# A change to a kernel

A Trainium2 kernel in Tile for eight cores. Each change is traced through the code before it is run; then its result is given, and at the end why.

## The inputs

From the reference program:

~~~python
kernel_name = 'mk_adj_resnorm_d1_adj_r2_3157d2'
~~~

The reference program's inputs, by name, type and shape, before any split over the cores:

~~~text
x: bfloat16 [64, 128, 512]
adj: bfloat16 [64, 128, 128]
L0_gnn_n2e_q_w: bfloat16 [512, 512]
L0_gnn_n2e_q_b: bfloat16 [512]
L0_gnn_n2e_k_w: bfloat16 [512, 512]
L0_gnn_n2e_k_b: bfloat16 [512]
L0_gnn_n2e_v_w: bfloat16 [512, 512]
L0_gnn_n2e_v_b: bfloat16 [512]
L0_gnn_e2n_q_w: bfloat16 [512, 512]
L0_gnn_e2n_q_b: bfloat16 [512]
L0_gnn_e2n_k_w: bfloat16 [512, 512]
L0_gnn_e2n_k_b: bfloat16 [512]
L0_gnn_e2n_v_w: bfloat16 [512, 512]
L0_gnn_e2n_v_b: bfloat16 [512]
L0_gnn_norm1_g: bfloat16 [512]
L0_gnn_norm1_b: bfloat16 [512]
L0_gnn_norm2_g: bfloat16 [512]
L0_gnn_norm2_b: bfloat16 [512]
L0_gnn_norm3_g: bfloat16 [512]
L0_gnn_norm3_b: bfloat16 [512]
L0_gnn_ffn_w1: bfloat16 [2048, 512]
L0_gnn_ffn_b1: bfloat16 [2048]
L0_gnn_ffn_w2: bfloat16 [512, 2048]
L0_gnn_ffn_b2: bfloat16 [512]
~~~

## The kernel

This version passes the check below.

~~~python
from contextlib import ExitStack
from concourse import mybir
from concourse.libnrt import (
    TRN2_NUM_CORES_PER_NODE as NODE,
    PhysicalAddress,
    get_dma_mask_from_physical,
    logical_to_physical_core_id,
)
from concourse.masks import make_identity
BF = mybir.dt.bfloat16
F32 = mybir.dt.float32
ALU = mybir.AluOpType
ACT = mybir.ActivationFunctionType
NG = 8
PG = 2
NP = NG // PG
P = 128
T = PG * P
D = 512
H = 8
MASK = -1.0e30
EPS = 1e-5
PRE = "L0_gnn_"
def input_shard_spec():
    spec = {
        "x": (("core_a", "core_b", "hbm"), None, None),
        "adj": (("core_a", "core_b", "hbm"), None, None),
    }
    for w in ("n2e_v_w", "e2n_q_w", "e2n_k_w", "e2n_v_w", "ffn_w1", "ffn_w2"):
        spec[PRE + w] = (("core_a", "core_b"), "hbm")
    return spec
def bc_mid(ap, n):
    return ap.unsqueeze(1).to_broadcast([ap.shape[0], n, ap.shape[1]])
def route(logical, src_rank, dst_rank, node_id_4):
    base = logical - logical % 8
    me = logical_to_physical_core_id(base + src_rank, node_id_4)
    peer = logical_to_physical_core_id(base + dst_rank, node_id_4)
    pa = PhysicalAddress.from_phys(peer)
    return pa.pnc, pa.rid, get_dma_mask_from_physical(me, peer)
def arms_count():
    every = [[route(k, k % 8, 0, par) for k in range(NODE) if k % 8] for par in (0, 1)]
    return NODE if every[0] == every[1] else 4 * NODE
BIAS = {'av': 1, 'st': 1, 'q1': 0, 'nt': -1, 's0': -20, 'eT': 0, 'z': -3, 'rs': -10, 'v2': 0, 'nfT': 0, 'f1': 1, 'xtb': -20, 'y': 5, 'o': 3, 'b': 1, 'hT': -5, 'rc': -1, 'nf': -20, 'xT': -20, 'nfb': -5, 'f2': 0, 'pr': 3, 'n': 10, 'm0': 1, 'mv': -5, 'xs': 0, 'k1': -5, 'q2': -5, 'v1': -1, 'k2': 0, 'r': -3, 'pt': 1, 'pts': 0, 'm1': 1}
def kind_of(t):
    k = t.writes[0] if t.writes else None
    if isinstance(k, tuple):
        if isinstance(k[0], tuple):
            return "b" if k[1] == "b" else k[1]
        return k[2] if len(k) == 3 and isinstance(k[2], str) else k[0]
    return None
class Task:
    __slots__ = ("costs", "fn", "reads", "writes", "prio", "dma", "stage", "deps", "start", "end", "eng", "left", "users", "table", "ready")
class Plan:
    HOP = 0.12
    def __init__(self, pools, reserve):
        self.free = {k: list(v) for k, v in pools.items()}
        self.reserve = reserve
        self.tasks, self.writers, self.need, self.nuse, self.where = [], {}, {}, {}, {}
        self.readers = {}
    def buf(self, key, pool, n=1):
        self.need[key] = (pool, n)
        self.nuse[key] = 0
        return key
    def add(self, costs, fn, r=(), w=(), prio=0, dma=None, after=(), table=None, ready=0.0):
        t = Task()
        t.costs, t.fn, t.reads, t.writes, t.dma, t.table, t.ready = costs, fn, tuple(r), tuple(w), dma, table, ready
        t.stage = prio
        t.prio = (prio + BIAS.get(kind_of(t), 0), len(self.tasks))
        t.deps = set(after)
        for k in t.reads:
            t.deps.update(self.writers.get(k, ()))
        for k in t.writes:
            if k in t.reads:
                t.deps.update(self.readers.get(k, ()))
        t.deps.discard(t)
        for k in t.reads:
            self.readers.setdefault(k, []).append(t)
        for k in t.writes:
            self.writers.setdefault(k, []).append(t)
        for k in set(t.reads) | set(t.writes):
            if k in self.nuse:
                self.nuse[k] += 1
        t.start = t.end = t.eng = None
        self.tasks.append(t)
        return t
    def simulate(self):
        import heapq
        pending = sorted(self.tasks, key=lambda t: t.prio)
        users = {}
        for t in self.tasks:
            t.left = len(t.deps)
            for d in t.deps:
                users.setdefault(d, []).append(t)
        at = {t: t.ready for t in self.tasks}
        ready = [t for t in pending if t.left == 0]
        busy, order = {}, []
        dma_free, table, queues = 0.0, "exp", {}
        now, wake, release = 0.0, [0.0], []
        alloc = set()
        nuse = dict(self.nuse)
        done = 0
        stages = sorted({t.stage for t in self.tasks})
        count = {s: 0 for s in stages}
        for t in self.tasks:
            count[t.stage] += 1
        first = 0
        ticks = {}
        TICK, PHASE = 3.413, 1.69
        while done < len(self.tasks):
            if not wake:
                left = [t for t in self.tasks if t.start is None]
                raise RuntimeError(f"stuck: {[(t.prio, t.reads, t.writes) for t in left[:6]]} {[ (k, len(v)) for k, v in self.free.items()]}")
            now = heapq.heappop(wake)
            while release and release[0][0] <= now + 1e-9:
                _, _, t = heapq.heappop(release)
                for k in set(t.reads) | set(t.writes):
                    if k in nuse:
                        nuse[k] -= 1
                        if nuse[k] == 0:
                            self.free[self.need[k][0]].extend(self.where[k])
            again = True
            while again:
                again = False
                blocked = set()
                for t in ready:
                    if at[t] > now + 1e-9:
                        continue
                    engs = [(c, e) for e, c in t.costs.items() if busy.get(e, 0.0) <= now + 1e-9]
                    if not engs:
                        continue
                    want = {}
                    for k in t.writes:
                        if k in self.need and k not in alloc:
                            p, n = self.need[k]
                            want[p] = want.get(p, 0) + n
                    spare = {p: self.reserve(p, t.stage, self.stage_now) for p in want}
                    if any(len(self.free[p]) < n + spare[p] or p in blocked for p, n in want.items()):
                        if all(spare[p] == 0 for p in want):
                            blocked.update(want)
                        continue
                    c, e = min(engs)
                    if t.table and t.table != table:
                        c += 1.28
                        table = t.table
                    for k in t.writes:
                        if k in self.need and k not in alloc:
                            p, n = self.need[k]
                            self.where[k] = [self.free[p].pop(0) for _ in range(n)]
                            alloc.add(k)
                    if e == "PE":
                        k = int((now - PHASE) // TICK)
                        hot = ticks.get(k - 1, 0.0) >= 3060
                        rate = (2400 if ticks.get(k - 2, 0.0) < 3060 else 1950) if hot else 1200
                        cols = c * 1950
                        c = cols / rate
                        ticks[k] = ticks.get(k, 0.0) + cols
                    count[t.stage] -= 1
                    t.start, t.eng, t.end = now, e, now + c
                    fin = t.end
                    if t.dma:
                        if len(queues.setdefault(e, [])) >= 8:
                            t.end = max(t.end, queues[e][-8] + c)
                        dma_free = max(dma_free, t.end + t.dma[0]) + t.dma[1]
                        fin = dma_free + 0.9
                        queues[e].append(fin)
                    busy[e] = t.end
                    order.append(t)
                    done += 1
                    heapq.heappush(wake, t.end)
                    heapq.heappush(release, (t.end + self.HOP, len(order), t))
                    heapq.heappush(wake, t.end + self.HOP)
                    ready.remove(t)
                    for u in users.get(t, ()):
                        hop = 0.0 if e == "PE" and "PE" in u.costs else self.HOP
                        at[u] = max(at[u], fin + hop)
                        u.left -= 1
                        if u.left == 0:
                            ready.append(u)
                            heapq.heappush(wake, at[u])
                    ready.sort(key=lambda x: x.prio)
                    again = True
                    break
            while first < len(stages) - 1 and count[stages[first]] == 0:
                first += 1
            self.stage_now = stages[first]
        self.total = max(t.end for t in order)
        return order
    stage_now = 0
TABLES = [("A1", 5), ("A1", 7), ("A1", 6), ("A1", 0), ("A1", 2), ("A1", 3), ("A2", 2), ("A1", 1), ("A2", 1), ("A2", 0), ("A2", 3), ("A1", 4), ("A2", 6), ("F", 0), ("F", 1), ("A2", 7), ("A2", 4), ("A2", 5), ("F", 2), ("F", 3), ("F", 6), ("F", 7), ("F", 4), ("F", 5)]
def gates(exps, gelus):
    prev, cur, kind = [], [], None
    for name, n in TABLES:
        if (name == "F") != kind:
            prev, cur, kind = cur, [], name == "F"
        new = [t for (q, f), t in gelus.items() if 2 * q + f // 4 == n] if kind else [t for (w, g, par, h2), t in exps.items() if (w, g) == (name, n)]
        for t in new:
            t.deps.update(prev)
        cur = cur + new
def to_rank0(tc, cc, sems, first, srcs, recvs, slot, outs):
    nc = tc.nc
    for arm in tc.SwitchCoreId([mybir.EngineType.Pool, mybir.EngineType.SP], n=arms_count()):
        rank = arm.logical % 8
        logical = arm.logical % NODE
        if rank:
            pid, rid, mask = route(logical, rank, 0, arm.node_id_4)
            for sem, src, recv in zip(sems, srcs, recvs):
                cc.remote_dma(slot(recv, rank - 1), src, remote_sem=cc.sems[sem], pid=pid, routing_id=rid, dma_engine_mask=mask)
        else:
            if first:
                cc.wait_entry_barrier(synchronizes=[recvs[0]])
            total = sum(route(logical, r, 0, arm.node_id_4)[2].bit_count() for r in range(1, 8))
            for src, (own, rest) in zip(srcs, outs):
                nc.sync.dma_start(own, src)
            for sem, recv, (own, rest) in zip(sems, recvs, outs):
                cc.wait_inc(cc.sems[sem], total, acquire=[recv])
                nc.sync.dma_start(rest, recv)
STAGE = {("L1", 0): 4, ("L1", 3): 10, ("A1", 0): 20, ("L1", 2): 28, ("L2", 0): 31, ("A1", 3): 34, ("A1", 2): 39, ("L1", 1): 40, ("A1", 1): 41, ("L2", 1): 42, ("A2", 0): 52, ("A2", 1): 56, ("F", 0): 57, ("L2", 3): 58, ("L2", 2): 61, ("A2", 3): 65, ("F", 1): 71, ("A2", 2): 76, ("F", 3): 86, ("F", 2): 96}
ORDER = list(STAGE)
NSLOT = 46
EXP_HEADS = 4
def kernel(tc, ins, outs):
    nc = tc.nc
    out = outs[0]
    I = {k[len(PRE):]: v for k, v in ins.items() if k.startswith(PRE)}
    x_d, adj_d = ins["x"], ins["adj"]
    groups = [list(range(8))]
    lastp = [n // 2 for kind, n in TABLES if kind == "F"][-1]
    last2 = [lastp * PG + gl for gl in range(PG)]
    last_a2 = [n // PG for kind, n in TABLES if kind == "A2"][-1]
    te, ve, se, ge = nc.tensor, nc.vector, nc.scalar, nc.gpsimd
    es = ExitStack()
    es2 = ExitStack()
    const = es.enter_context(tc.tile_pool(name="const", bufs=1))
    psp = es.enter_context(tc.psum_pool(name="psp", bufs=1))
    banks = [psp.tile([P, 512], F32, name=f"bank{i}") for i in range(8)]
    slots = [const.tile([P, 1024], BF, name=f"slot{i}") for i in range(NSLOT)]
    ident = const.tile([P, P], BF, name="ident")
    neghalf = const.tile([P, 1], F32, name="neghalf")
    epscol = const.tile([P, 1], F32, name="epscol")
    sqpre = const.tile([P, 1], F32, name="sqpre")
    xs = const.tile([P, NG, D], BF, name="xs")
    nn = const.tile([P, NG, D], BF, name="nn")
    mb = const.tile([P, NG, P], BF, name="mb")
    mbT = const.tile([P, NG, P], BF, name="mbT")
    wqk = const.tile([P, 8, D], BF, name="wqk")
    wq, wk = wqk[:, 0:4, :], wqk[:, 4:8, :]
    recv = [const.tile([P, 8, 4 * P], BF, name=f"wg{i}") for i in range(2)]
    recv += [const.tile([P, 8, 8 * P], BF, name=f"wg{i}") for i in (2, 3)]
    vecs = const.tile([48, P], BF, name="vecs")
    bcol = const.tile([P, 48], F32, name="bcol")
    bcolb = const.tile([P, 48], BF, name="bcolb")
    rownames = ["n2e_v_b", "e2n_v_b", "norm2_g", "norm2_b", "ffn_b2", "norm3_g", "norm3_b"]
    rows = {v: const.tile([P, D], BF, name="row_" + v) for v in rownames}
    orecv = {g: nc.dram_tensor(f"orecv{g}", [7, P, D], BF) for g in range(NG) if g not in last2}
    orecv[last2[0]], orecv[last2[1]] = recv[0][:, 0:7, :], wqk[:, 0:7, :]
    out_t = out.rearrange("(r g) n d -> g n r d", g=NG)
    out_v = out.rearrange("(r g) n d -> g r n d", g=NG)
    vrow = {}
    vlist = ["n2e_q_b", "n2e_k_b", "e2n_q_b", "e2n_k_b", "norm1_g", "norm1_b", "norm2_g", "norm2_b"]
    for i, v in enumerate(vlist):
        vrow[v] = 4 * i
    def reserve(pool, stage, now):
        ahead = stage - now
        if pool == "S":
            return 0 if ahead < 20 else (8 if ahead < 40 else 12)
        return 0 if ahead < 10 else (2 if ahead < 20 else 3)
    plan = Plan({"S": slots, "B": banks}, reserve)
    where = plan.where
    def S(key, i=0):
        return where[key][i]
    def bank(key, i=0):
        return where[key][i]
    def f32(t):
        return t[:].bitcast(F32)
    def b16(t):
        return t[:].bitcast(BF)
    def add(costs, fn, **kw):
        return plan.add(costs, fn, **kw)
    def eng_copy(e, o, i):
        if e == "ACT":
            se.copy(o, i)
        else:
            ve.tensor_copy(o, i)
    st = 0
    def dma(o, i, lat, w, prio=0):
        add({"SP": 0.37}, lambda e: nc.sync.dma_start(o(), i), w=w, prio=prio, dma=(0.8, lat))
    def ident_fn(e):
        make_identity(nc, ident[:])
        ge.memset(neghalf[:], -0.5)
        ge.memset(epscol[:], EPS)
    add({"Pool": 2.2}, ident_fn, w=["ident"], prio=0)
    def xload(a, b, prio):
        dma(lambda: xs[:, a:b, :], x_d[a:b].rearrange("g n d -> n g d"), 0.39 * (b - a), [("xs", g) for g in range(a, b)], prio=prio)
    for k in ("natq", "natk"):
        plan.buf(k, "S", 2)
    plan.buf("adjs", "S")
    for k in ("nat4", "nat1", "nat2"):
        plan.buf(k, "S")
    wq_v = I["n2e_q_w"].rearrange("(h a p) d -> h p a d", h=2, p=P)
    wk_v = I["n2e_k_w"].rearrange("(h a p) d -> h p a d", h=2, p=P)
    def v3(t, a):
        return t[:].rearrange("p (a d) -> p a d", a=a)
    wn4 = ["n2e_v_w", "e2n_q_w", "e2n_k_w", "e2n_v_w"]
    xload(0, 1, 0)
    xload(1, 2, 0)
    dma(lambda: v3(S("natq", 0), 2), wq_v[0], 0.8, ["natq0", "natq"])
    dma(lambda: v3(S("natq", 1), 2), wq_v[1], 0.8, ["natq1", "natq"])
    for i, v in enumerate(vlist[:2]):
        dma(lambda i=i: vecs[4 * i:4 * i + 4, :], I[v].rearrange("(c p) -> c p", p=P), 0.01, ["vecs0"])
    dma(lambda: v3(S("natk", 0), 2), wk_v[0], 0.8, ["natk0", "natk"])
    for i in range(2):
        dma(lambda i=i: S("nat4")[:, i * 256:(i + 1) * 256], I[wn4[i]][:, :], 0.2, ["nat4a", "nat4"])
    dma(lambda: v3(S("natk", 1), 2), wk_v[1], 0.8, ["natk1", "natk"])
    dma(lambda: v3(S("adjs"), 8), adj_d.rearrange("g i j -> i g j"), 1.46, ["adjs"])
    xload(2, 4, 0)
    def load_row(v, prio, ready):
        add({"Pool": 0.6}, lambda e: ge.dma_start(rows[v][:], I[v][:].unsqueeze(0).to_broadcast([P, D])), w=["row_" + v], prio=prio, dma=(1.3, 0.4), ready=ready)
    load_row("n2e_v_b", 1, 6.0)
    for i in range(2, 4):
        dma(lambda i=i: S("nat4")[:, i * 256:(i + 1) * 256], I[wn4[i]][:, :], 0.2, ["nat4b", "nat4"])
    xload(4, 8, 0)
    for i, v in list(enumerate(vlist))[2:]:
        dma(lambda i=i: vecs[4 * i:4 * i + 4, :], I[v].rearrange("(c p) -> c p", p=P), 0.01, ["vecs"])
    dma(lambda: vecs[32:48, :], I["ffn_b1"].rearrange("(c p) -> c p", p=P), 0.02, ["vecs"])
    dma(lambda: v3(S("nat1"), 4), I["ffn_w1"].rearrange("(i p) c -> p i c", p=P), 0.8, ["nat1"])
    dma(lambda: S("nat2")[:], I["ffn_w2"][:, :], 0.8, ["nat2"])
    def tr8(srcs, dst, r, w, prio, key, split=False):
        n = len(srcs)
        plan.buf(key, "B")
        def pe(e):
            t = b16(bank(key))
            for i, s in enumerate(srcs):
                te.transpose(t[:, i * P:(i + 1) * P], s(), ident[:])
        add({"PE": 0.07 * n}, pe, r=list(r) + ["ident"], w=[key], prio=prio)
        add({"DVE": 0.6 if n == 8 else 0.33, "ACT": 0.9 if n == 8 else 0.48},
            lambda e: eng_copy(e, dst(), b16(bank(key))[:, 0:n * P].rearrange("p (c a k) -> p c a k", k=P, a=2) if split else
                               b16(bank(key))[:, 0:n * P].rearrange("p (a k) -> p a k", k=P)), r=[key], w=w, prio=prio)
    def x_transpose(p, prio):
        plan.buf(("xT", p), "S")
        for gl in range(PG):
            g = p * PG + gl
            tr8([lambda g=g, c=c: xs[:, g, c * P:(c + 1) * P] for c in range(4)],
                lambda p=p, gl=gl: v3(S(("xT", p)), 4)[:, :, gl * P:(gl + 1) * P], [("xs", g)], [("xT", p)], prio, ("xtb", g))
    def w_full(nat, dst, name, h, prio):
        tr8([lambda a=a, c=c: v3(S(nat, h), 2)[:, a, c * P:(c + 1) * P] for c in range(4) for a in range(2)],
            lambda: dst[:, :, h * 256:(h + 1) * 256].rearrange("p c (a k) -> p c a k", k=P), [f"{nat}{h}", nat], [f"{name}{h}"], prio, (name, "b", h), split=True)
    send = ["send0", "send1", "send2", "send3"]
    for s in send:
        plan.buf(s, "S")
    cc = [None]
    def gather(i, prio):
        def fn(e):
            inc = cc[0].remote_dma_broadcast_einops(recv[i][:], S(send[i])[:, 0:recv[i].shape[2]], remote_sem=cc[0].sems[i], repeat="R p f -> S p R f")
            cc[0].wait_inc(cc[0].sems[i], inc, acquire=[recv[i][:]])
        add({"Pool": 0.3}, fn, r=[send[i]], w=[f"wg{i}"], prio=prio, dma=(1.5, 2.9 if i < 2 else 5.8))
    plan.buf("warmb", "B")
    plan.buf("zero", "S")
    add({"DVE": 0.35}, lambda e: ve.memset(S("zero")[:, 0:512], 0.0), w=["zero"], prio=-5)
    def warm(e):
        for _ in range(6):
            te.matmul(bank("warmb")[:], S("zero")[:, 0:P], S("zero")[:, 0:512], start=True, stop=True)
    add({"PE": 1.58}, warm, r=["zero"], w=["warmb"], prio=-5)
    x_transpose(0, 0)
    w_full("natq", wq, "wq", 0, 0)
    w_full("natq", wq, "wq", 1, 1)
    w_full("natk", wk, "wk", 0, 1)
    w_full("natk", wk, "wk", 1, 2)
    tr8([lambda w=w, j=j: S("nat4")[:, w * 256 + j * P:w * 256 + (j + 1) * P] for w in (0, 1) for j in range(2)],
        lambda: v3(S("send0"), 8)[:, 0:4, :], ["nat4a"], ["send0"], -1, "s0b")
    gather(0, -1)
    tr8([lambda w=w, j=j: S("nat4")[:, w * 256 + j * P:w * 256 + (j + 1) * P] for w in (2, 3) for j in range(2)],
        lambda: v3(S("send1"), 8)[:, 0:4, :], ["nat4b"], ["send1"], 21, "s1b")
    gather(1, 21)
    tr8([lambda i=i, j=j: v3(S("nat1"), 4)[:, i, j * P:(j + 1) * P] for i in range(4) for j in range(2)],
        lambda: v3(S("send2"), 8), ["nat1"], ["send2"], 41, "s2b")
    gather(2, 41)
    tr8([lambda j=j: S("nat2")[:, j * P:(j + 1) * P] for j in range(8)],
        lambda: v3(S("send3"), 8), ["nat2"], ["send3"], 42, "s3b")
    gather(3, 42)
    for k in ("nat4a", "nat4b"):
        for t in plan.readers[k]:
            t.reads += ("nat4",)
            plan.nuse["nat4"] += 1
    def bcol_part(lo, hi, key, name, prio):
        plan.buf(("bt", lo), "B")
        add({"PE": 0.07}, lambda e: te.transpose(b16(bank(("bt", lo)))[:, 0:48], vecs[:], ident[0:48, 0:48]) if lo else
            te.transpose(b16(bank(("bt", lo)))[:, 0:8], vecs[0:8, :], ident[0:8, 0:8]), r=[key, "ident"], w=[("bt", lo)], prio=prio)
        def cp(e):
            ve.tensor_copy(bcol[:, lo:hi], b16(bank(("bt", lo)))[:, lo:hi])
            if lo:
                ve.tensor_copy(bcolb[:], b16(bank(("bt", lo)))[:, 0:48])
        add({"DVE": 0.2 if lo else 0.08}, cp, r=[("bt", lo)], w=[name], prio=prio)
    bcol_part(0, 8, "vecs0", "bcol0", 0)
    bcol_part(8, 48, "vecs", "bcol", 22)
    def mask_T(hf):
        key = ("mt", hf)
        plan.buf(key, "B")
        sl = slice(hf * 4, hf * 4 + 4)
        def pe(e):
            for g in range(4):
                te.transpose(b16(bank(key))[:, g * P:(g + 1) * P], v3(S("adjs"), 8)[:, hf * 4 + g, :], ident[:])
        add({"PE": 0.28}, pe, r=["adjs", "ident"], w=[key], prio=6)
        add({"DVE": 0.34}, lambda e: ve.tensor_scalar(mbT[:, sl, :], b16(bank(key))[:, 0:512].rearrange("p (a k) -> p a k", k=P), 0.0, MASK, ALU.is_le, ALU.mult),
            r=[key], w=[("mbT", hf)], prio=6)
    mask_T(0)
    mask_T(1)
    add({"Pool": 3.6}, lambda e: ge.tensor_scalar(mb[:], v3(S("adjs"), 8), 0.0, MASK, ALU.is_le, ALU.mult), r=["adjs"], w=["mb"], prio=25, ready=22.0)
    for i in (1, 2, 3):
        if i > 1:
            x_transpose(i, STAGE["L1", i] - 8)
        else:
            x_transpose(i, 8)
    for i, v in enumerate(rownames[1:]):
        load_row(v, 26, 18.0 + 2 * i)
    def wblk(w):
        return recv[(w - 1) // 2], ((w - 1) % 2) * 2
    def wT(w, c, a):
        if w == 0:
            return wq[:, c, a * P:(a + 1) * P]
        if w == -1:
            return wk[:, c, a * P:(a + 1) * P]
        r, o = wblk(w)
        blk = o + c % 2
        return r[:, 2 * a + c // 2, blk * P:(blk + 1) * P]
    def wTrow(w, c):
        r, o = wblk(w)
        blk = o + c % 2
        return r[:, c // 2::2, blk * P:(blk + 1) * P]
    def w1T(c, f):
        blk = (f % 4) * 2 + c % 2
        return recv[2][:, 2 * (f // 4) + c // 2, blk * P:(blk + 1) * P]
    def w2Trow(f):
        return recv[3][:, f // 8::2, (f % 8) * P:(f % 8 + 1) * P]
    WK = {0: "wq", -1: "wk", 1: "wg0", 2: "wg0", 3: "wg1s", 4: "wg1s"}
    plan.buf("fk", "B")
    plan.buf("fv", "B")
    plan.buf("betab", "S")
    kb0, g10, b10 = vrow["e2n_k_b"], vrow["norm1_g"], vrow["norm1_b"]
    def fold_k(e):
        for a in range(4):
            for c in range(4):
                te.matmul(bank("fk")[:, a:a + 1], wT(3, c, a), bcolb[:, b10 + c:b10 + c + 1], start=(c == 0), stop=(c == 3), skip_group_check=True)
    def fold_v(e):
        for c in range(4):
            te.matmul(bank("fv")[:].rearrange("p (a k) -> p a k", a=4), v3(S("betab"), 8)[:, c, :], wTrow(4, c), start=(c == 0), stop=(c == 3))
    def scale_w(e, c):
        w = recv[1][:, c // 2::2, :].rearrange("p s (w j k) -> p s w j k", w=2, j=2)[:, :, :, c % 2, :]
        ge.tensor_scalar(w, w, bcol[:, g10 + c:g10 + c + 1], None, ALU.mult)
    add({"Pool": 1.1}, lambda e: ge.tensor_copy(v3(S("betab"), 8)[:, 0:4, :], bcolb[:, b10:b10 + 4].unsqueeze(2).to_broadcast([P, 4, P])), r=["bcol"], w=["betab"], prio=30)
    tk = add({"PE": 0.38}, fold_k, r=["wg1", "bcol"], w=["fk"], prio=40)
    tv = add({"PE": 1.055}, fold_v, r=["wg1", "betab"], w=["fv"], prio=40)
    add({"DVE": 0.13}, lambda e: ve.tensor_tensor(bcol[:, kb0:kb0 + 4], bank("fk")[:, 0:4], bcol[:, kb0:kb0 + 4], ALU.add), r=["fk", "bcol"], w=["bcolk"], prio=40)
    add({"DVE": 0.605}, lambda e: ve.tensor_tensor(rows["e2n_v_b"][:], bank("fv")[:], rows["e2n_v_b"][:], ALU.add), r=["fv", "row_e2n_v_b"], w=["row2"], prio=40)
    for c in range(4):
        add({"Pool": 2.2}, lambda e, c=c: scale_w(e, c), r=["wg1", "bcol"], w=["wg1s"], prio=41, after=[tk, tv])
    def lin_T(w, bname, src, key, prio):
        b0 = vrow[bname]
        bk = "bcol0" if b0 < 8 else ("bcolk" if w == 3 else "bcol")
        plan.buf(key, "S")
        for a2 in range(2):
            pk = (key, "b", a2)
            plan.buf(pk, "B")
            def pe(e, a2=a2, pk=pk):
                pt = bank(pk)[:].rearrange("p (a t) -> p a t", a=2)
                for a1 in range(2):
                    a = a2 * 2 + a1
                    for c in range(4):
                        te.matmul(pt[:, a1, :], wT(w, c, a), v3(S(src), 4)[:, c, :], start=(c == 0), stop=(c == 3), skip_group_check=True)
            def ev(e, a2=a2, pk=pk):
                pt = bank(pk)[:].rearrange("p (a t) -> p a t", a=2)
                dst = v3(S(key), 4)
                for a1 in range(2):
                    a = a2 * 2 + a1
                    bias = bcol[:, b0 + a:b0 + a + 1]
                    if e == "ACT":
                        se.activation(dst[:, a, :], pt[:, a1, :], ACT.Identity, bias=bias)
                    else:
                        ve.tensor_scalar(dst[:, a, :], pt[:, a1, :], bias, None, ALU.add)
            add({"PE": 1.055}, pe, r=[src, WK[w] + (str(a2) if w <= 0 else "")], w=[pk], prio=prio)
            add({"ACT": 0.72, "DVE": 0.8}, ev, r=[pk, bk], w=[key], prio=prio)
    def lin_V(w, brow, src, key, prio):
        plan.buf(key, "S")
        for gl in range(PG):
            pk = (key, "b", gl)
            plan.buf(pk, "B")
            def pe(e, gl=gl, pk=pk):
                for c in range(4):
                    te.matmul(bank(pk)[:].rearrange("p (a k) -> p a k", a=4), v3(S(src), 4)[:, c, gl * P:(gl + 1) * P], wTrow(w, c), start=(c == 0), stop=(c == 3))
            add({"PE": 1.055}, pe, r=[src, WK[w]], w=[pk], prio=prio)
            add({"DVE": 0.605}, lambda e, gl=gl, pk=pk: ve.tensor_tensor(v3(S(key), 2)[:, gl, :], bank(pk)[:], rows[brow][:], ALU.add),
                r=[pk, "row2" if w == 4 else "row_" + brow], w=[key], prio=prio)
    def rstd_act(sm, key, prio):
        add({"ACT": 0.2}, lambda e: se.activation(sm[:, 8:9], sm[:, 7:8], ACT.Sqrt, bias=epscol[:]), r=[(key, "mv"), "sqrt"], w=[(key, "vv")], prio=prio, table="sqrt")
        add({"DVE": 0.07}, lambda e: ve.reciprocal(sm[:, 9:10], sm[:, 8:9]), r=[(key, "vv")], w=[(key, "rs")], prio=prio)
    def stats_tail(src, sk, sm, key, prio):
        add({"DVE": 0.6}, lambda e: ve.bn_stats(sm[:, 0:6], src()), r=[sk], w=[(key, "st")], prio=prio)
        add({"DVE": 0.075}, lambda e: ve.bn_aggr(sm[:, 6:8], sm[:, 0:6]), r=[(key, "st")], w=[(key, "mv")], prio=prio)
        rstd_act(sm, key, prio)
    def stats(src, sk, sm, key, prio):
        box = {}
        def g(e):
            ge.tensor_scalar(sm[:, 8:9], sm[:, 7:8], EPS, None, ALU.add)
            ge.tensor_tensor(sm[:, 9:10], sm[:, 8:9], neghalf[:], ALU.pow)
            if box.get("user") and box["user"].eng == "ACT":
                ge.tensor_scalar(sm[:, 10:11], sm[:, 6:7], sm[:, 9:10], -1.0, ALU.mult, ALU.mult)
        add({"DVE": 0.6}, lambda e: ve.bn_stats(sm[:, 0:6], src()), r=[sk], w=[(key, "st")], prio=prio)
        add({"DVE": 0.075}, lambda e: ve.bn_aggr(sm[:, 6:8], sm[:, 0:6]), r=[(key, "st")], w=[(key, "mv")], prio=prio)
        add({"Pool": 0.85}, g, r=[(key, "mv"), "ident"], w=[(key, "rs")], prio=prio)
        return box
    def normalize(e, o, i, sm):
        if e == "ACT":
            se.activation(o, i, ACT.Identity, bias=sm[:, 10:11], scale=sm[:, 9:10])
        else:
            ve.tensor_scalar(o, i, sm[:, 6:7], sm[:, 9:10], ALU.subtract, ALU.mult)
    exps = {}
    gelus = {}
    def attn(which, p, gl, q, k, v, mask, mk, dkey, prio):
        g = p * PG + gl
        tsl = slice(gl * P, (gl + 1) * P)
        K = lambda n: (which, g, n)
        sm = const.tile([P, 36], F32, name=f"sm_{which}_{g}")
        for par in range(2):
            plan.buf(K(f"s{par}"), "B")
            plan.buf(K(f"m{par}"), "S")
        plan.buf(K("pr"), "S")
        plan.buf(K("pt"), "B")
        plan.buf(K("pts"), "S")
        plan.buf(K("av"), "B")
        plan.buf(K("r"), "S")
        def f_s(e):
            kT, qT = v3(S(k), 4), v3(S(q), 4)
            for hh in range(4):
                for par in range(2):
                    sl = slice(par * 64, par * 64 + 64)
                    te.matmul(bank(K(f"s{par}"))[:, hh * P:(hh + 1) * P], qT[sl, hh, tsl], kT[sl, hh, tsl], start=True, stop=True, skip_group_check=True)
        add({"PE": 0.40}, f_s, r=[q, k], w=[K("s0"), K("s1")], prio=prio)
        for par in range(2):
            for h2 in range(0, 4, EXP_HEADS):
                hs = range(h2, h2 + EXP_HEADS)
                def f_m(e, par=par, hs=hs):
                    m = f32(S(K(f"m{par}")))
                    s = bank(K(f"s{par}"))
                    for hh in hs:
                        i = 2 * hh + par
                        ve.tensor_tensor_reduce(m[:, hh * P:(hh + 1) * P], s[:, hh * P:(hh + 1) * P], mask[:, g, :], -0.125, 3.0e38, ALU.add, ALU.min, sm[:, 12 + i:13 + i])
                def f_e(e, par=par, hs=hs):
                    m = f32(S(K(f"m{par}")))
                    pr = v3(S(K("pr")), 8)
                    for hh in hs:
                        i = 2 * hh + par
                        se.activation(pr[:, i, :], m[:, hh * P:(hh + 1) * P], ACT.Exp, bias=sm[:, 12 + i:13 + i], scale=-1.0, accum_out=sm[:, 20 + i:21 + i])
                add({"DVE": 0.21 * EXP_HEADS}, f_m, r=[K(f"s{par}"), mk], w=[K(f"m{par}"), K(f"mm{par}{h2}")], prio=prio)
                exps[which, g, par, h2] = add({"ACT": 0.386 * EXP_HEADS}, f_e, r=[K(f"mm{par}{h2}")], w=[K("pr"), K(f"e{par}")], prio=prio, table="exp")
            for h2 in range(0, 4, EXP_HEADS):
                t = exps[which, g, par, h2]
                t.reads += (K(f"m{par}"),)
                plan.nuse[K(f"m{par}")] += 1
        for par in range(2):
            def f_t(e, par=par):
                pr = v3(S(K("pr")), 8)
                t = b16(bank(K("pt")))
                for hh in range(4):
                    i = 2 * hh + par
                    te.transpose(t[:, i * P:(i + 1) * P], pr[:, i, :], ident[:])
            add({"PE": 0.27}, f_t, r=[K(f"e{par}")], w=[K("pt")], prio=prio)
        for t in plan.writers[K("pt")]:
            t.reads += (K("pr"),)
            plan.nuse[K("pr")] += 1
        add({"DVE": 0.6, "ACT": 0.9}, lambda e: eng_copy(e, S(K("pts"))[:], b16(bank(K("pt")))), r=[K("pt")], w=[K("pts")], prio=prio)
        add({"DVE": 0.1}, lambda e: ve.reciprocal(sm[:, 28:36], sm[:, 20:28]), r=[K("e0"), K("e1")], w=[K("rc")], prio=prio)
        def f_av(e):
            for i in range(8):
                te.matmul(bank(K("av"))[:, i * 64:(i + 1) * 64], v3(S(K("pts")), 8)[:, i, :], v3(S(v), 2)[:, gl, i * 64:(i + 1) * 64], start=True, stop=True, skip_group_check=True)
        add({"PE": 0.28}, f_av, r=[K("pts"), v], w=[K("av")], prio=prio)
        add({"DVE": 0.61}, lambda e: ve.tensor_tensor(f32(S(K("r"))).rearrange("p (h d) -> p h d", h=8), bank(K("av"))[:].rearrange("p (h d) -> p h d", h=8),
                                                      sm[:, 28:36].unsqueeze(2).to_broadcast([P, 8, 64]), ALU.mult),
            r=[K("av"), K("rc")], w=[K("r")], prio=prio)
        def f_x(e):
            (ge if e == "Pool" else ve).tensor_tensor(f32(S(K("r"))), f32(S(K("r"))), xs[:, g, :], ALU.add)
        add({"Pool": 1.11}, f_x, r=[K("r"), ("xs", g)], w=[K("r")], prio=prio)
        box = stats(lambda: f32(S(K("r"))), K("r"), sm, K("ln"), prio)
        if which == "A1":
            plan.buf(K("n"), "S")
            ndst = lambda: S(K("n"))[:, 0:D]
        else:
            ndst = lambda: nn[:, g, :]
        box["user"] = add({"DVE": 0.46, "ACT": 0.8}, lambda e: normalize(e, ndst(), f32(S(K("r"))), sm), r=[K("r"), (K("ln"), "rs")], w=[K("n")], prio=prio)
        plan.buf(K("nt"), "B")
        def f_nt(e):
            for c in range(4):
                te.transpose(b16(bank(K("nt")))[:, c * P:(c + 1) * P], ndst()[:, c * P:(c + 1) * P], ident[:])
        if which == "A1":
            nkey, ev = K("n"), None
        elif p != last_a2:
            nkey, ev = K("nf"), None
            add({"Pool": 2.22}, lambda e: (ge.tensor_tensor(nn[:, g, :], nn[:, g, :], rows["norm2_g"][:], ALU.mult),
                                           ge.tensor_tensor(nn[:, g, :], nn[:, g, :], rows["norm2_b"][:], ALU.add)),
                r=[K("n"), "row_norm2_b", "row_norm2_g"], w=[K("nf")], prio=prio)
        else:
            nkey, ev = K("n"), 1
        g0, b0 = vrow["norm2_g"], vrow["norm2_b"]
        def f_ev(e):
            dst = v3(S(dkey), 4)
            for c in range(4):
                i = b16(bank(K("nt")))[:, c * P:(c + 1) * P]
                if e == "ACT":
                    se.activation(dst[:, c, tsl], i, ACT.Identity, bias=bcol[:, b0 + c:b0 + c + 1], scale=bcol[:, g0 + c:g0 + c + 1])
                else:
                    ve.tensor_scalar(dst[:, c, tsl], i, bcol[:, g0 + c:g0 + c + 1], bcol[:, b0 + c:b0 + c + 1], ALU.mult, ALU.add)
        add({"PE": 0.27}, f_nt, r=[nkey, "ident"], w=[K("nt")], prio=prio)
        if ev:
            add({"DVE": 1.0, "ACT": 1.15}, f_ev, r=[K("nt"), "bcol"], w=[dkey], prio=prio)
            add({"Pool": 2.22}, lambda e: (ge.tensor_tensor(nn[:, g, :], nn[:, g, :], rows["norm2_g"][:], ALU.mult),
                                           ge.tensor_tensor(nn[:, g, :], nn[:, g, :], rows["norm2_b"][:], ALU.add)),
                r=[K("n"), "row_norm2_b", "row_norm2_g"], w=[K("n"), K("nf")], prio=prio + 8)
        else:
            add({"DVE": 0.33, "ACT": 0.48}, lambda e: eng_copy(e, v3(S(dkey), 4)[:, :, tsl], b16(bank(K("nt")))[:, 0:D].rearrange("p (c k) -> p c k", c=4)),
                r=[K("nt")], w=[dkey], prio=prio)
    oc, sqt = [None], [None]
    def ffn_out(g, K, sm, pr, z, tail=False):
        sm2 = const.tile([P, 36], F32, name=f"sm_G_{g}")
        add({"DVE": 0.67}, lambda e: ve.scalar_tensor_tensor(z(), z(), sm[:, 9:10], xs[:, g, :], ALU.mult, ALU.add),
            r=[K("y"), K("t1"), (K("l3"), "rs"), ("xs", g)], w=[K("y"), K("z")], prio=pr)
        if tail:
            stats_tail(z, K("z"), sm2, K("l4"), pr)
            box = {}
        else:
            box = stats(z, K("z"), sm2, K("l4"), pr)
        halves = [slice(0, D // 2), slice(D // 2, D)] if g == last2[1] else [slice(0, D)]
        box["user"] = add({"DVE": 0.46} if tail else {"DVE": 0.46, "ACT": 0.8}, lambda e: [normalize(e, nn[:, g, c], z()[:, c], sm2) for c in halves], r=[K("y"), (K("l4"), "rs")], w=[K("o")], prio=pr)
        def f_send(e):
            first = oc[0] is None
            if first:
                es2.close()
                oc[0] = es.enter_context(tc.collective(replica_groups=groups, shared_outs=[o if i in last2 else o[:] for i, o in orecv.items()], sems=NG + 1))
            o = orecv[g]
            if g not in last2:
                to_rank0(tc, oc[0], [g], first, [nn[:, g, :]], [o[:]], lambda v, r: v[r], [(out_v[g][0], out_v[g][1:8])])
            elif g == last2[0]:
                to_rank0(tc, oc[0], [g], False, [nn[:, g, :]], [o], lambda v, r: v[:, r, :], [(out_t[g][:, 0, :], out_t[g][:, 1:8, :])])
            else:
                cs = [slice(i * D // 2, (i + 1) * D // 2) for i in range(2)]
                to_rank0(tc, oc[0], [g, NG], False, [nn[:, g, c] for c in cs], [o[:, :, c] for c in cs], lambda v, r: v[:, r, :],
                         [(out_t[g][:, 0, c], out_t[g][:, 1:8, c]) for c in cs])
        add({"Pool": 0.9}, f_send, r=[K("o"), "wg0", "wg1", "wg2", "wg3"], w=[("sent", g)], prio=pr + 2)
    def ffn_last(p, g, gl, K, sm, pr):
        st = const.tile([P, 24], F32, name=f"sm_last{g}")
        plan.buf(K("f3"), "B")
        CH = [("f2", 0, 3), ("f3", 3, 4)]
        for b, a0, a1 in CH:
            def pe(e, b=b, a0=a0, a1=a1):
                o = bank(K(b))[:, 0:(a1 - a0) * P]
                te.matmul(o, ident[:], nn[:, g, a0 * P:a1 * P], start=True, stop=False, skip_group_check=True)
                for f in range(16):
                    te.matmul(o.rearrange("p (a k) -> p a k", k=P), v3(S(("hT", p, f // 4)), 4)[:, f % 4, gl * P:(gl + 1) * P], w2Trow(f)[:, a0:a1, :],
                              start=False, stop=(f == 15), skip_group_check=True)
            add({"PE": 1.12 * (a1 - a0)}, pe, r=[("hT", p, f4) for f4 in range(4)] + ["wg3", "ident", ("A2", g, "nfb")], w=[K(b)], prio=pr)
            for a in range(a0, a1):
                add({"DVE": 0.2}, lambda e, a=a, a0=a0, b=b: ve.bn_stats(st[:, 6 * a:6 * a + 6], bank(K(b))[:, (a - a0) * P:(a - a0 + 1) * P]), r=[K(b)], w=[K("st")], prio=pr)
        add({"DVE": 0.1}, lambda e: ve.bn_aggr(sm[:, 6:8], st[:]), r=[K("st")], w=[(K("l3"), "mv")], prio=pr)
        rstd_act(sm, K("l3"), pr)
        def t1(e):
            z = f32(S(K("y")))
            for b, a0, a1 in CH:
                ve.scalar_tensor_tensor(z[:, a0 * P:a1 * P], bank(K(b))[:, 0:(a1 - a0) * P], sm[:, 6:7], rows["norm3_g"][:, a0 * P:a1 * P], ALU.subtract, ALU.mult)
        add({"DVE": 0.78}, t1, r=[K("f2"), K("f3"), (K("l3"), "mv"), "row_norm3_g"], w=[K("y"), K("t1")], prio=pr)
        ffn_out(g, K, sm, pr, lambda: f32(S(K("y"))), True)
    def ffn(p, prio):
        for f4 in range(4):
            plan.buf(("hT", p, f4), "S")
        for f2 in range(8):
            pk = ("f1", p, f2)
            plan.buf(pk, "B")
            def pe(e, f2=f2, pk=pk):
                pt = bank(pk)[:].rearrange("p (a t) -> p a t", a=2)
                for f1 in range(2):
                    for c in range(4):
                        te.matmul(pt[:, f1, :], w1T(c, f2 * 2 + f1), v3(S(("nfT", p)), 4)[:, c, :], start=(c == 0), stop=(c == 3), skip_group_check=True)
            def ge_(e, f2=f2, pk=pk):
                pt = bank(pk)[:].rearrange("p (a t) -> p a t", a=2)
                for f1 in range(2):
                    f = f2 * 2 + f1
                    se.activation(v3(S(("hT", p, f // 4)), 4)[:, f % 4, :], pt[:, f1, :], ACT.Gelu, bias=bcol[:, 32 + f:33 + f])
            add({"PE": 1.055}, pe, r=[("nfT", p), "wg2"], w=[pk], prio=prio)
            gelus[p, f2] = add({"ACT": 0.72}, ge_, r=[pk, "bcol"], w=[("hT", p, f2 // 2)], prio=prio, table="gelu")
        for gl in range(PG):
            g = p * PG + gl
            K = lambda n, g=g: ("F", g, n)
            sm = const.tile([P, 36], F32, name=f"sm_F_{g}")
            add({"Pool": 1.11}, lambda e, g=g: ge.tensor_tensor(nn[:, g, :], nn[:, g, :], rows["ffn_b2"][:], ALU.add),
                r=[("A2", g, "nf"), "row_ffn_b2"] + ([] if p == last_a2 else [("A2", g, "nt")]), w=[("A2", g, "nfb")], prio=prio)
            add({"Pool": 1.11}, lambda e, g=g: ge.tensor_tensor(xs[:, g, :], xs[:, g, :], rows["norm3_b"][:], ALU.add),
                r=[("xs", g), "row_norm3_b", ("A2", g, "n")], w=[("xs", g)], prio=prio)
            plan.buf(K("f2"), "B")
            plan.buf(K("y"), "S")
            if g in last2:
                if gl == 0:
                    sqt[0] = add({"ACT": 0.2}, lambda e: se.activation(sqpre[:], epscol[:], ACT.Sqrt), r=["ident"], w=["sqrt"], prio=prio, table="sqrt", after=[t for t in gelus.values()])
                if gl == PG - 1:
                    ffn_last(p, g, gl, K, sm, prio + 1)
                    continue
            for f4 in range(4):
                def pe2(e, f4=f4, gl=gl, K=K):
                    for fi in range(4):
                        f = f4 * 4 + fi
                        te.matmul(bank(K("f2"))[:].rearrange("p (a k) -> p a k", a=4), v3(S(("hT", p, f4)), 4)[:, fi, gl * P:(gl + 1) * P], w2Trow(f), start=(f == 0), stop=(f == 15))
                add({"PE": 1.055}, pe2, r=[("hT", p, f4), "wg3"] + ([K("f2")] if f4 else []), w=[K("f2")], prio=prio + 1)
            pr = prio + 1
            y = lambda K=K: f32(S(K("y")))
            add({"DVE": 0.605}, lambda e, g=g, y=y, K=K: ve.tensor_tensor(y(), bank(K("f2"))[:], nn[:, g, :], ALU.add), r=[K("f2"), ("A2", g, "nfb")], w=[K("y")], prio=pr)
            if g in last2:
                stats_tail(y, K("y"), sm, K("l3"), pr)
            else:
                stats(y, K("y"), sm, K("l3"), pr)
            add({"DVE": 0.67}, lambda e, y=y, sm=sm: ve.scalar_tensor_tensor(y(), y(), sm[:, 6:7], rows["norm3_g"][:], ALU.subtract, ALU.mult),
                r=[K("y"), (K("l3"), "mv"), "row_norm3_g"], w=[K("y"), K("t1")], prio=pr)
            ffn_out(g, K, sm, pr, y, g in last2)
    for kind, p in ORDER:
        prio = STAGE[kind, p]
        if kind == "L1":
            lin_T(0, "n2e_q_b", ("xT", p), ("q1", p), prio)
            lin_T(-1, "n2e_k_b", ("xT", p), ("k1", p), prio)
            lin_V(1, "n2e_v_b", ("xT", p), ("v1", p), prio + 1)
        elif kind == "A1":
            plan.buf(("eT", p), "S")
            for gl in range(PG):
                attn("A1", p, gl, ("q1", p), ("k1", p), ("v1", p), mbT, ("mbT", p // 2), ("eT", p), prio + gl)
        elif kind == "L2":
            lin_T(2, "e2n_q_b", ("xT", p), ("q2", p), prio)
            lin_T(3, "e2n_k_b", ("eT", p), ("k2", p), prio)
            lin_V(4, "e2n_v_b", ("eT", p), ("v2", p), prio + 1)
        elif kind == "A2":
            plan.buf(("nfT", p), "S")
            for gl in range(PG):
                attn("A2", p, gl, ("q2", p), ("k2", p), ("v2", p), mb, "mb", ("nfT", p), prio + gl)
        else:
            ffn(p, prio)
    gates(exps, gelus)
    sqt[0].deps.update(gelus.values())
    order = plan.simulate()
    with es:
        cc[0] = es2.enter_context(tc.collective(replica_groups=groups, shared_outs=[r[:] for r in recv], sems=4))
        with tc.manual_schedule(engines={mybir.EngineType.PE, mybir.EngineType.Activation, mybir.EngineType.DVE, mybir.EngineType.Pool, mybir.EngineType.SP}):
            for t in order:
                t.fn(t.eng)
~~~

## The check

Each version is built for the chip and then run in the instruction-level simulator with its race detector on. The run must end, and the outputs must be finite and agree with the reference within bounds. A version can fail by a data race, a semaphore race, a deadlock, NaN or inf, wrong values, a read of memory that it has not written, or a refusal by the build. The simulator fills memory that was never written with NaN and refuses most reads of bytes that still belong to an earlier tile. Tile gives a tile its slot at its first write; tiles of one tag take their slots in the order in which the code first writes them, while other ready work may be reordered; a deadlock over slots is found when the kernel is built.

## Change 1, to the kernel above

~~~diff
--- before.py
+++ after.py
@@ -28,6 +28,8 @@
     }
     for w in ("n2e_v_w", "e2n_q_w", "e2n_k_w", "e2n_v_w", "ffn_w1", "ffn_w2"):
         spec[PRE + w] = (("core_a", "core_b"), "hbm")
+    for v in ("norm1_g", "norm1_b"):
+        spec[PRE + v] = ("hbm",)
     return spec
 def bc_mid(ap, n):
     return ap.unsqueeze(1).to_broadcast([ap.shape[0], n, ap.shape[1]])
@@ -244,11 +246,12 @@
     mbT = const.tile([P, NG, P], BF, name="mbT")
     wqk = const.tile([P, 8, D], BF, name="wqk")
     wq, wk = wqk[:, 0:4, :], wqk[:, 4:8, :]
-    recv = [const.tile([P, 8, 4 * P], BF, name=f"wg{i}") for i in range(2)]
+    recv = [const.tile([P, 8, 4 * P + 4 * i], BF, name=f"wg{i}") for i in range(2)]
     recv += [const.tile([P, 8, 8 * P], BF, name=f"wg{i}") for i in (2, 3)]
-    vecs = const.tile([48, P], BF, name="vecs")
-    bcol = const.tile([P, 48], F32, name="bcol")
-    bcolb = const.tile([P, 48], BF, name="bcolb")
+    vecs = const.tile([42, P], BF, name="vecs")
+    bcol = const.tile([P, 42], F32, name="bcol")
+    bv2 = const.tile([P, 4], F32, name="bv2")
+    betar = const.tile([P, 2 * P], BF, name="betar")
     rownames = ["n2e_v_b", "e2n_v_b", "norm2_g", "norm2_b", "ffn_b2", "norm3_g", "norm3_b"]
     rows = {v: const.tile([P, D], BF, name="row_" + v) for v in rownames}
     orecv = {g: nc.dram_tensor(f"orecv{g}", [7, P, D], BF) for g in range(NG) if g not in last2}
@@ -256,7 +259,7 @@
     out_t = out.rearrange("(r g) n d -> g n r d", g=NG)
     out_v = out.rearrange("(r g) n d -> g r n d", g=NG)
     vrow = {}
-    vlist = ["n2e_q_b", "n2e_k_b", "e2n_q_b", "e2n_k_b", "norm1_g", "norm1_b", "norm2_g", "norm2_b"]
+    vlist = ["n2e_q_b", "n2e_k_b", "e2n_q_b", "e2n_k_b", "norm2_g", "norm2_b"]
     for i, v in enumerate(vlist):
         vrow[v] = 4 * i
     def reserve(pool, stage, now):
@@ -321,7 +324,9 @@
     xload(4, 8, 0)
     for i, v in list(enumerate(vlist))[2:]:
         dma(lambda i=i: vecs[4 * i:4 * i + 4, :], I[v].rearrange("(c p) -> c p", p=P), 0.01, ["vecs"])
-    dma(lambda: vecs[32:48, :], I["ffn_b1"].rearrange("(c p) -> c p", p=P), 0.02, ["vecs"])
+    dma(lambda: vecs[24:40, :], I["ffn_b1"].rearrange("(c p) -> c p", p=P), 0.02, ["vecs"])
+    dma(lambda: vecs[40:42, :], I["norm1_g"].rearrange("(c p) -> c p", p=P), 0.01, ["vecs"])
+    add({"Pool": 0.6}, lambda e: ge.dma_start(betar[:], I["norm1_b"][:].unsqueeze(0).to_broadcast([P, 2 * P])), w=["betar"], prio=2, dma=(1.3, 0.2), ready=9.0)
     dma(lambda: v3(S("nat1"), 4), I["ffn_w1"].rearrange("(i p) c -> p i c", p=P), 0.8, ["nat1"])
     dma(lambda: S("nat2")[:], I["ffn_w2"][:, :], 0.8, ["nat2"])
     def tr8(srcs, dst, r, w, prio, key, split=False):
@@ -368,8 +373,27 @@
     tr8([lambda w=w, j=j: S("nat4")[:, w * 256 + j * P:w * 256 + (j + 1) * P] for w in (0, 1) for j in range(2)],
         lambda: v3(S("send0"), 8)[:, 0:4, :], ["nat4a"], ["send0"], -1, "s0b")
     gather(0, -1)
-    tr8([lambda w=w, j=j: S("nat4")[:, w * 256 + j * P:w * 256 + (j + 1) * P] for w in (2, 3) for j in range(2)],
-        lambda: v3(S("send1"), 8)[:, 0:4, :], ["nat4b"], ["send1"], 21, "s1b")
+    plan.buf("s1b", "B")
+    def s1_pe(e):
+        t = b16(bank("s1b"))
+        for i, (w, j) in enumerate([(2, 0), (3, 0), (2, 1), (3, 1)]):
+            te.transpose(t[:, i * P:(i + 1) * P], S("nat4")[:, w * 256 + j * P:w * 256 + (j + 1) * P], ident[:])
+    def s1_ev(e):
+        dst = S("send1")[:, 0:512].rearrange("p (w j k) -> p w j k", w=2, j=2)
+        for j in range(2):
+            i = b16(bank("s1b"))[:, j * 256:(j + 1) * 256].rearrange("p (w k) -> p w k", w=2)
+            if e == "ACT":
+                se.activation(dst[:, :, j, :], i, ACT.Copy, scale=bcol[:, 40 + j:41 + j])
+            else:
+                ve.tensor_scalar(dst[:, :, j, :], i, bcol[:, 40 + j:41 + j], None, ALU.mult)
+    def s1_beta(e):
+        acc = S("send1")[:, 512:516].bitcast(F32)
+        for i in range(2):
+            ve.tensor_tensor_reduce(S("betaj")[:, 0:256], S("nat4")[:, (2 + i) * 256:(3 + i) * 256], betar[:], 1.0, 0.0, ALU.mult, ALU.add, acc[:, i:i + 1])
+    plan.buf("betaj", "S")
+    add({"PE": 0.28}, s1_pe, r=["nat4b", "ident"], w=["s1b"], prio=21)
+    add({"DVE": 0.46, "ACT": 0.75}, s1_ev, r=["s1b", "bcol"], w=["send1"], prio=21)
+    add({"DVE": 0.7}, s1_beta, r=["nat4b", "betar"], w=["betaj", "send1"], prio=21)
     gather(1, 21)
     tr8([lambda i=i, j=j: v3(S("nat1"), 4)[:, i, j * P:(j + 1) * P] for i in range(4) for j in range(2)],
         lambda: v3(S("send2"), 8), ["nat1"], ["send2"], 41, "s2b")
@@ -383,15 +407,13 @@
             plan.nuse["nat4"] += 1
     def bcol_part(lo, hi, key, name, prio):
         plan.buf(("bt", lo), "B")
-        add({"PE": 0.07}, lambda e: te.transpose(b16(bank(("bt", lo)))[:, 0:48], vecs[:], ident[0:48, 0:48]) if lo else
+        add({"PE": 0.07}, lambda e: te.transpose(b16(bank(("bt", lo)))[:, 0:42], vecs[:], ident[0:42, 0:42]) if lo else
             te.transpose(b16(bank(("bt", lo)))[:, 0:8], vecs[0:8, :], ident[0:8, 0:8]), r=[key, "ident"], w=[("bt", lo)], prio=prio)
         def cp(e):
             ve.tensor_copy(bcol[:, lo:hi], b16(bank(("bt", lo)))[:, lo:hi])
-            if lo:
-                ve.tensor_copy(bcolb[:], b16(bank(("bt", lo)))[:, 0:48])
-        add({"DVE": 0.2 if lo else 0.08}, cp, r=[("bt", lo)], w=[name], prio=prio)
+        add({"DVE": 0.12 if lo else 0.08}, cp, r=[("bt", lo)], w=[name], prio=prio)
     bcol_part(0, 8, "vecs0", "bcol0", 0)
-    bcol_part(8, 48, "vecs", "bcol", 22)
+    bcol_part(8, 42, "vecs", "bcol", 20)
     def mask_T(hf):
         key = ("mt", hf)
         plan.buf(key, "B")
@@ -431,28 +453,22 @@
         return recv[2][:, 2 * (f // 4) + c // 2, blk * P:(blk + 1) * P]
     def w2Trow(f):
         return recv[3][:, f // 8::2, (f % 8) * P:(f % 8 + 1) * P]
-    WK = {0: "wq", -1: "wk", 1: "wg0", 2: "wg0", 3: "wg1s", 4: "wg1s"}
-    plan.buf("fk", "B")
+    WK = {0: "wq", -1: "wk", 1: "wg0", 2: "wg0", 3: "wg1", 4: "wg1"}
     plan.buf("fv", "B")
     plan.buf("betab", "S")
-    kb0, g10, b10 = vrow["e2n_k_b"], vrow["norm1_g"], vrow["norm1_b"]
-    def fold_k(e):
+    kb0 = vrow["e2n_k_b"]
+    def fold_sum(e):
+        part = recv[1][:, :, 512:516].bitcast(F32).rearrange("p (a h) w -> p a h w", h=2)
+        ge.tensor_tensor(bv2[:], part[:, :, 0, 1], part[:, :, 1, 1], ALU.add)
+        for h in range(2):
+            ge.tensor_tensor(bcol[:, kb0:kb0 + 4], bcol[:, kb0:kb0 + 4], part[:, :, h, 0], ALU.add)
+    def fold_v(e):
         for a in range(4):
-            for c in range(4):
-                te.matmul(bank("fk")[:, a:a + 1], wT(3, c, a), bcolb[:, b10 + c:b10 + c + 1], start=(c == 0), stop=(c == 3), skip_group_check=True)
-    def fold_v(e):
-        for c in range(4):
-            te.matmul(bank("fv")[:].rearrange("p (a k) -> p a k", a=4), v3(S("betab"), 8)[:, c, :], wTrow(4, c), start=(c == 0), stop=(c == 3))
-    def scale_w(e, c):
-        w = recv[1][:, c // 2::2, :].rearrange("p s (w j k) -> p s w j k", w=2, j=2)[:, :, :, c % 2, :]
-        ge.tensor_scalar(w, w, bcol[:, g10 + c:g10 + c + 1], None, ALU.mult)
-    add({"Pool": 1.1}, lambda e: ge.tensor_copy(v3(S("betab"), 8)[:, 0:4, :], bcolb[:, b10:b10 + 4].unsqueeze(2).to_broadcast([P, 4, P])), r=["bcol"], w=["betab"], prio=30)
-    tk = add({"PE": 0.38}, fold_k, r=["wg1", "bcol"], w=["fk"], prio=40)
-    tv = add({"PE": 1.055}, fold_v, r=["wg1", "betab"], w=["fv"], prio=40)
-    add({"DVE": 0.13}, lambda e: ve.tensor_tensor(bcol[:, kb0:kb0 + 4], bank("fk")[:, 0:4], bcol[:, kb0:kb0 + 4], ALU.add), r=["fk", "bcol"], w=["bcolk"], prio=40)
+            te.matmul(bank("fv")[:, a * P:(a + 1) * P], v3(S("betab"), 8)[:, a, :], ident[:], start=True, stop=True, skip_group_check=True)
+    add({"Pool": 0.4}, fold_sum, r=["wg1", "bcol"], w=["bcolk", "bv2"], prio=30)
+    add({"Pool": 1.1}, lambda e: ge.tensor_copy(v3(S("betab"), 8)[:, 0:4, :], bv2[:].unsqueeze(2).to_broadcast([P, 4, P])), r=["bv2"], w=["betab"], prio=30)
+    add({"PE": 0.28}, fold_v, r=["betab", "ident"], w=["fv"], prio=40)
     add({"DVE": 0.605}, lambda e: ve.tensor_tensor(rows["e2n_v_b"][:], bank("fv")[:], rows["e2n_v_b"][:], ALU.add), r=["fv", "row_e2n_v_b"], w=["row2"], prio=40)
-    for c in range(4):
-        add({"Pool": 2.2}, lambda e, c=c: scale_w(e, c), r=["wg1", "bcol"], w=["wg1s"], prio=41, after=[tk, tv])
     def lin_T(w, bname, src, key, prio):
         b0 = vrow[bname]
         bk = "bcol0" if b0 < 8 else ("bcolk" if w == 3 else "bcol")
@@ -680,7 +696,7 @@
                 pt = bank(pk)[:].rearrange("p (a t) -> p a t", a=2)
                 for f1 in range(2):
                     f = f2 * 2 + f1
-                    se.activation(v3(S(("hT", p, f // 4)), 4)[:, f % 4, :], pt[:, f1, :], ACT.Gelu, bias=bcol[:, 32 + f:33 + f])
+                    se.activation(v3(S(("hT", p, f // 4)), 4)[:, f % 4, :], pt[:, f1, :], ACT.Gelu, bias=bcol[:, 24 + f:25 + f])
             add({"PE": 1.055}, pe, r=[("nfT", p), "wg2"], w=[pk], prio=prio)
             gelus[p, f2] = add({"ACT": 0.72}, ge_, r=[pk, "bcol"], w=[("hT", p, f2 // 2)], prio=prio, table="gelu")
         for gl in range(PG):
~~~

### Trace

1. The diff, in order.
 - `input_shard_spec`: norm1_g and norm1_b are split over "hbm".
 - Tiles: `wg1` becomes [P, 8, 516], `vecs` [42, P], `bcol` [P, 42]. New tiles are `bv2` [P, 4] F32 and `betar` [P, 256] BF. `bcolb` goes.
 - `vlist` drops norm1, so norm2_g is at 16 and norm2_b at 20.
 - DMAs: ffn_b1 goes to rows 24:40, norm1_g to rows 40:42, norm1_b to `betar` from Pool.
 - The `tr8` of send1 becomes `s1_pe`, `s1_ev` and `s1_beta`, with buffers s1b and betaj.
 - `bcol_part(8, 42, ..., 20)` replaces (8, 48, ..., 22).
 - The folds become `fold_sum` and a new `fold_v`. `scale_w` and key wg1s go.
 - The Gelu bias index is now 24 + f.

2. Shard shapes. A weight of 512 x 512 under (("core_a","core_b"), "hbm") is [128, 256], as `nat4` uses it: 256 columns per weight. norm1_g split over "hbm" has 256 elements, so "(c p) -> c p" gives 2 rows, matching `vecs[40:42, :]`. norm1_b broadcasts to [P, 256], matching `betar`. These agree.

3. Column indices. The six names in `vlist` fill rows 0..23. ffn_b1 fills 24..39, read as 24 + f for f = 0, 7, 15: columns 24, 31, 39. norm1_g is at 40 and 41. The transpose yields 42 bf16 columns, an even count with unit step, so the half-word pairing that the Trainium skill's PSUM page describes leaves each element in place.

4. Is the algebra right? In `s1_pe` the order (2,0), (3,0), (2,1), (3,1) puts j = 0 in columns 0:256 and j = 1 in 256:512. `dst[:, :, j, :]` returns it to (w, j, k), the old layout. The scale varies with input feature, which is the partition after the transpose: `bcol[:, 40+j]`. `s1_beta` sums nat4 row times beta into acc[:, 0] for k and acc[:, 1] for v. Send columns 512:516 are 8 bytes at byte 1024, two aligned F32.

5. Receive side. `wT` reads slot 2a + c // 2, so slot = (a h), as `part` is split. The row step is 516 bf16 = 258 F32, whole. `bv2` adds h = 0 and 1 of index 1; the k bias adds both h of index 0. In `fold_v` the output [m, n] is the sum over p of bv2[p, a] times ident[p, n], giving bv2[n, a] on every partition. The values come out right. `fold_sum` runs on Pool with SBUF operands only, so no PSUM rule is touched.

6. Space. The growth is 64 bytes for wg1, 512 for `betar` and 16 for `bv2`, less `bcolb`. Large tiles total about 180 KiB, under about 208 KiB. The output receive buffer aliases `recv[0]`, not `recv[1]`, so its shape is unaffected.

7. Who writes each new read? `betar`: its writer is added in the DMA section, before `s1_beta`, so that dependency is found. nat4b: likewise. Both nat4b readers are then given "nat4", so the slot is kept. gather(1) is added after both writers of send1 and depends on both.

8. Does `s1_ev` get a dependency on "bcol"? `add` resolves reads with `t.deps.update(self.writers.get(k, ()))` at the moment of the call. `add({"DVE": 0.46, "ACT": 0.75}, s1_ev, r=["s1b", "bcol"], ...)` stands above `bcol_part(8, 42, "vecs", "bcol", 20)`. At that call `writers["bcol"]` is empty; `bcol_part(0, 8, ...)` writes "bcol0", and also later. So `s1_ev` depends on s1b only. `kernel` emits `for t in order`, the planned order, so a copy emitted later cannot be a producer for an earlier read.

9. Does priority 20 against 21 save the order? Priority only decides among ready tasks. SP DMA estimates from the plan's model: transfers up to natk1 end near 5.6, adjs 7.0, x[2:4] 7.8, nat4b about 8.2, landing at 9.1 with the 0.9 tail. x[4:8] adds 1.56, to 9.8. norm1_g is the 21st SP DMA; with 8 outstanding it waits for the 13th, the first nat4b DMA, ending near 8.9. It therefore lands near 11 at the earliest. gather(0), sent near 7, adds 2.9 to `dma_free` ahead of the late vecs transfers, pushing them to 13 or more.

10. Is PE held by lower priorities from 9 to 13? The warm matmuls give 1.58 * 1950 = 3081 columns, above 3060, so the next tick runs at 2400. Then q1 and k1 of pair 0 cost 0.86 each and end near 9 to 10. v1 waits for wg0, L1 of pair 3 for x[6:8]. Only masks, x transposes and scores remain, so PE has idle moments.

11. Do banks hold `s1_pe` back? Its stage of 21 against stage 0 needs 4 free banks of 8. Near 9 mask, k1 and xT banks can block it; they release within about a microsecond, and one pair of scores leaves 6. So `s1_pe` runs near 10, and `s1_ev` at 21 precedes `f_m` at 21 by index, on ACT or DVE. The copy into `bcol[:, 8:42]` follows after vecs lands.

12. Effect. `s1_ev` is emitted with `bcol[:, 40:42]` never written; only columns 0:8 hold data. The later copy becomes a write after that read. The fill there is NaN, so send1 and every k2 and v2 would carry it if the read were let through.

13. Weighing. Layout, sums and space hold. The missing edge in step 8 is certain; that the plan places the read first rests on timing estimates, with a margin of a microsecond or more. The forecast is a read of unwritten `bcol` columns, with NaN as its visible form.

Verdict before the run: it reads memory that it has not written, or goes out of bounds (chance of passing: 22 in 100).

### Result

The version read memory that it had not written, or went out of bounds.

~~~text
concourse.bass_interp.WorkerFailure: Worker process crashed during simulation: 1 (exit code 1), 2 (exit code 1), 3 (exit code 1), 4 (exit code 1), 5 (exit code 1), 6 (exit code 1), 7 (exit code 1), 8 (exit code 1)
Worker 1 raised RuntimeError: Attempt to read data for sbuf tensor bcol_168 (id: 66) accessed memory that's uninitialized
(The other workers' errors are in this exception's `raised`, and on stderr.)
~~~

## Trying a fix

Step 8 found it: `s1_ev` names "bcol" before any task writes it, so the edge is missing, and the uninitialized `bcol_168` on workers 1 to 8 is likely its `bcol[:, 40 + j:41 + j]`. The repair must supply that edge once `bcol_part(8, 42, ...)` exists.

~~~diff
--- before.py
+++ after.py
@@ -393,5 +393,5 @@
     plan.buf("betaj", "S")
     add({"PE": 0.28}, s1_pe, r=["nat4b", "ident"], w=["s1b"], prio=21)
-    add({"DVE": 0.46, "ACT": 0.75}, s1_ev, r=["s1b", "bcol"], w=["send1"], prio=21)
+    s1_task = add({"DVE": 0.46, "ACT": 0.75}, s1_ev, r=["s1b", "bcol"], w=["send1"], prio=21)
     add({"DVE": 0.7}, s1_beta, r=["nat4b", "betar"], w=["betaj", "send1"], prio=21)
     gather(1, 21)
@@ -415,4 +415,5 @@
     bcol_part(0, 8, "vecs0", "bcol0", 0)
     bcol_part(8, 42, "vecs", "bcol", 20)
+    s1_task.deps.update(plan.writers["bcol"])
     def mask_T(hf):
         key = ("mt", hf)
~~~

`simulate` counts `deps` only after every task is added, so the late edge puts the copy into `bcol[:, 8:42]` ahead of `s1_ev` in `order`. The copy depends on vecs and ident, so no cycle arises. Bank s1b may be held longer while ("bt", 8) needs another bank, yet eight banks leave room. The main risk is a fault hidden behind the first, in the 516-column gather or the scaled ACT copy; the traced arithmetic holds. Chance of passing: 84 in 100.

The patched version produced NaN or inf.

~~~text
concourse.bass_interp.WorkerFailure: Worker process crashed during simulation: 2 (exit code 1), 3 (exit code 1), 5 (exit code 1), 7 (exit code 1), 8 (exit code 1)
Worker 2 raised bass_rust.NonfiniteError: slot17_125 has 1 nan elements, 0.0015140503875968993%
(The other workers' errors are in this exception's `raised`, and on stderr.)
~~~

### A second try, on top of the first

The first cause was right as far as the run shows: `bcol_168` is gone, and another fault shows. One NaN at 0.00151404% means 66048 elements, 128 times 516, so `slot17_125` is likely the `send1` slice that `gather(1)` reads, the only 516-column read. `s1_beta` puts two F32 sums in columns 512:516 through `.bitcast(F32)`, while the broadcast reads four BF elements there. A low half of an F32 is arbitrary mantissa bits; exponent bits all set in BF, about one in 256, read as inf or, nearly always, NaN. With 256 low halves per core, some cores can fail and others pass; the message lists workers 2, 3, 5, 7 and 8. The repair can send genuine BF values: a rounded sum plus its remainder fill the same four columns and keep most precision.

~~~diff
--- before.py
+++ after.py
@@ -388,7 +388,9 @@
                 ve.tensor_scalar(dst[:, :, j, :], i, bcol[:, 40 + j:41 + j], None, ALU.mult)
     def s1_beta(e):
-        acc = S("send1")[:, 512:516].bitcast(F32)
+        acc = S("betaj")[:, 256:260].bitcast(F32)
         for i in range(2):
             ve.tensor_tensor_reduce(S("betaj")[:, 0:256], S("nat4")[:, (2 + i) * 256:(3 + i) * 256], betar[:], 1.0, 0.0, ALU.mult, ALU.add, acc[:, i:i + 1])
+        ve.tensor_copy(S("send1")[:, 512:514], acc)
+        ve.tensor_tensor(S("send1")[:, 514:516], acc, S("send1")[:, 512:514], ALU.subtract)
     plan.buf("betaj", "S")
     add({"PE": 0.28}, s1_pe, r=["nat4b", "ident"], w=["s1b"], prio=21)
@@ -460,8 +462,10 @@
     kb0 = vrow["e2n_k_b"]
     def fold_sum(e):
-        part = recv[1][:, :, 512:516].bitcast(F32).rearrange("p (a h) w -> p a h w", h=2)
+        part = recv[1][:, :, 512:516].rearrange("p (a h) w -> p a h w", h=2)
         ge.tensor_tensor(bv2[:], part[:, :, 0, 1], part[:, :, 1, 1], ALU.add)
         for h in range(2):
-            ge.tensor_tensor(bcol[:, kb0:kb0 + 4], bcol[:, kb0:kb0 + 4], part[:, :, h, 0], ALU.add)
+            ge.tensor_tensor(bv2[:], bv2[:], part[:, :, h, 3], ALU.add)
+            for j in (0, 2):
+                ge.tensor_tensor(bcol[:, kb0:kb0 + 4], bcol[:, kb0:kb0 + 4], part[:, :, h, j], ALU.add)
     def fold_v(e):
         for a in range(4):
~~~

Columns 512 and 513 carry the rounded k and v sums, 514 and 515 their remainders, all finite BF values, so no foreign bit pattern is sent. `fold_sum` adds 0 and 2 into the k bias, 1 and 3 into `bv2`, for both halves. The F32 scratch sits in unused columns of betaj, so space and the 516-column shape stay. Mixed F32 and BF inputs already occur in `f_x`. A later hidden fault, in the gather or the values, remains the main risk. Chance of passing: 85 in 100.

The patched version passed the check.

The run confirms that the last version passes, with the edge of the first try kept; it was not run on a chip. The late edge cures the missing order and adds none beyond what `s1_ev` needs. Sending rounded sums and remainders removes the NaN patterns from the broadcast, at the price of full F32 sums. The first try puts `bcol_168` "on workers 1 to 8", but the message gives it for worker 1 alone.

## Why change 1 failed

The deciding rule is in `add`: dependencies are formed at the call, with `t.deps.update(self.writers.get(k, ()))`, and code is emitted by `for t in order`. A priority ranks ready tasks and forms no edge. Before the change the send1 path was a plain `tr8` copy that read no `bcol`, and tasks that read "bcol", such as `scale_w`, were added after `bcol_part`. A chip would scale the e2n weights by whatever those SBUF bytes held, so that harm is real by the code.

The first fault hid a second one. The check looks at the sent elements in the dtype of the operand that the broadcast names, here BF, and not in the dtype in which they were written. Before the change `send1` held only BF values written as BF, so no element was half of another number. That fault is one of the check's typed view: the broadcast is a push, and `fold_sum` would have read the bytes back as F32. For this second fault the patch therefore only satisfies the check; the fault that a chip would meet is the one that the late edge removes.

The trace in hindsight. The forecast was right. Step 8 decided it, by finding `writers["bcol"]` empty at the call. Step 10 is false: "q1 and k1 of pair 0 cost 0.86 each". `lin_T` adds two PE tasks of 1.055 per call, so 1.055 * 1950 / 2400 = 0.86 is one half and each linear costs about 1.71 at that rate.

The times in steps 9 and 11 are hand estimates of `simulate`. The result settles their doubt: a `bcol` read does come before its write. It also settles the form left open in step 12: the read was refused. Step 13 is therefore false where it gives "NaN as its visible form", since the run stopped at the read. The NaN of the first try had another source. Step 4 checked that the two F32 in columns 512:516 are aligned, but not that the broadcast names those bytes as BF. The patched version mends both.

To carry over. In a planner that looks up writers when a task is added, check for every task given a new read key that all writers of that key are added above it in the code, or that another edge gives the order; priorities do not replace it. When bytes of one dtype travel in a tile of another, check what each operand on the way reads them as.
